# A change to a kernel

A Trainium2 kernel in raw Bass. Each change is traced through the code before it is run; then its result is given, and at the end why.

## The inputs

From the reference program:

~~~python
kernel_name = 'mk_vit_tower_postln_d2_tok_img1024_r4_194d34'
~~~

The reference program's inputs, by name, type and shape:

~~~text
x: float32 [8, 256, 64, 2]
L0_tok_log_dt: float32 [256]
L0_tok_inv_A_real: float32 [256, 64]
L0_tok_A_imag: float32 [256, 64]
L0_tok_B_ri: float32 [256, 64, 2]
L0_attn_Wqkv: float32 [256, 768]
L0_attn_Wout: float32 [256, 256]
L0_attn_head_scales: float32 [8]
L0_attn_head_dirs: float32 [8, 3]
L0_ffn_ln_g: float32 [256]
L0_ffn_ln_b: float32 [256]
L0_ffn_wq: float32 [256, 256]
L0_ffn_wk: float32 [256, 256]
L0_ffn_wv: float32 [256, 256]
L0_ffn_wo: float32 [256, 256]
L0_ffn_gate_w: float32 [8, 256]
L0_ffn_w1: float32 [8, 256, 1024]
L0_ffn_b1: float32 [8, 1024]
L0_ffn_w2: float32 [8, 1024, 256]
L0_ffn_b2: float32 [8, 256]
L1_attn_Wq: float32 [256, 128]
L1_attn_Wk: float32 [256, 128]
L1_attn_Wv: float32 [256, 256]
L1_attn_Wgk1: float32 [256, 16]
L1_attn_Wgk2: float32 [16, 128]
L1_attn_bgk2: float32 [128]
L1_attn_Wg: float32 [256, 256]
L1_attn_Wo: float32 [256, 256]
L1_attn_gw: float32 [64]
L1_ffn_W1: float32 [8, 256, 1024]
L1_ffn_b1: float32 [8, 1024]
L1_ffn_W2: float32 [8, 1024, 256]
L1_ffn_b2: float32 [8, 256]
L1_ffn_Wg: float32 [256, 8]
L1_ffn_bg: float32 [8]
~~~

## The kernel

This version passes the check below. Parts that the changes do not touch are left out, as marked.

~~~python
import numpy as np
from contextlib import ExitStack
import concourse.bass as bass
from concourse import mybir
fp32 = mybir.dt.float32
f32r = mybir.dt.float32r
bf16 = mybir.dt.bfloat16
i32 = mybir.dt.int32
u32 = mybir.dt.uint32
ALU = mybir.AluOpType
ACT = mybir.ActivationFunctionType
AX = mybir.AxisListType
P = 128
B, T, D = 8, 256, 256
# ... lines 15 to 18 left out
class Counted:
    def __init__(self, eng, sem):
        self.eng, self.sem, self.n = eng, sem, 0
# ... lines 22 to 25 left out
    def step(self, ins):
        self.mark(ins)
        self.eng.wait_ge(self.sem, self.n)
    def sync(self):
        if self.n:
            self.eng.wait_ge(self.sem, self.n)
# ... lines 32 to 43 left out
        self.gwgk1, self.gwgk2 = sb("gwgk1", [P, DC, 16]), sb("gwgk2", [16, P])
# ... lines 45 to 71 left out
def s4_tokens(nc, ctx, whole, x, log_dt, inv_a_real, a_imag, b_ri, h0, ident, xs, weights):
# ... lines 73 to 120 left out
        for _ in n:
# ... lines 122 to 136 left out
    with nc.Block() as block:
        @block.sync
        def _(sp):
            sp.dma_start(ea[:, 0:HF], log_dt).then_inc(loaded, 16)
            sp.dma_start(ea[:, HF:].rearrange("p (f n) -> p f n", f=HF),
                         inv_a_real.rearrange("(f p) n -> p f n", p=P)).then_inc(loaded, 16)
            sp.dma_start(aim[:, :, :], a_imag.rearrange("(f p) n -> p f n", p=P)).then_inc(loaded, 16)
            sp.dma_start(bin_[:, :, :, :], b_ri.rearrange("(f p) n r -> p f n r", p=P)).then_inc(loaded, 16)
# ... lines 145 to 147 left out
            for dst, src in weights.loads:
                sp.dma_start(dst, src).then_inc(weights.loaded, 16)
            for n in range(HF * NG):
                g, f = n // HF, n % HF
                sp.wait_ge(copied, n + 1)
# ... lines 153 to 156 left out
            for k in range(4):
                sp.wait_ge(stored[k], 16 * J * NG * HF // 4)
        @block.gpsimd
        def _(pool):
# ... lines 161 to 194 left out
        def _(dve):
# ... lines 196 to 252 left out
        def _(act):
# ... lines 254 to 277 left out
        def _(pe):
# ... lines 279 to 302 left out
class Signals:
    def __init__(self, nc, ctx, prefix):
        self.nc, self.ctx, self.prefix, self.all = nc, ctx, prefix, {}
    def __call__(self, name):
        if name not in self.all:
            self.all[name] = self.ctx.enter_context(self.nc.semaphore(f"{self.prefix}_{name}"))
# ... lines 309 to 314 left out
def rsqrt_steps(s, v, x, y, a):
    s.step(v.tensor_scalar(y.bitcast(i32), x.bitcast(i32), 1, None, ALU.logical_shift_right))
    s.step(v.tensor_scalar(y.bitcast(i32), y.bitcast(i32), -1.0, float(0x5F3759DF), ALU.mult, ALU.add))
    for _ in range(3):
# ... lines 319 to 332 left out
class Unit:
    def __init__(self, kind, pair, local, index, first):
        self.kind, self.pair, self.local, self.index = kind, pair, local, index
        self.causal = kind == "X0"
        self.heads = 8 if self.causal else 32
        self.quad = 2 if self.causal else 4
        self.vw = P // self.quad
        self.dim = 32 if self.causal else 8
# ... lines 341 to 345 left out
        self.group = index // 8
        self.third = (2 * pair + self.bb) % 3
# ... lines 348 to 350 left out
class Plan:
    SPREAD = [(.95, .7, .6, True, "qs{0}0 qs{0}1"), (.95, .7, .6, False, "ks{0}0 ks{0}1"),
              (.95, .7, .6, False, "qs{0}2 qs{0}3"), (.95, .7, .6, False, "ks{0}2 ks{0}3")]
    STAGES = {
# ... lines 355 to 357 left out
        "Y2": [(.95, .7, .6, True, "p0_t0 p0_t1"), (1.75, 1.7, 0, True, "p0_0"), (1.75, 1.7, 0, False, "p0_1"),
# ... lines 359 to 364 left out
        "Y1a": [(.95, .7, .6, True, "p1_t0 p1_t1"), (1.75, .7, 0, True, "p1_0"), (1.75, .7, 0, False, "p1_1"),
                (.95, .7, .6, True, "xf_t0 xf_t1")] +
               [slot for e in range(2) for slot in
                [(1.75, 0, 0, True, f"up{e}0+1"), (1.75, 0, 4.5, False, f"up{e}1"), (1.75, 0, 0, False, f"up{e}2+1"),
                 (1.75, 0, 4.5, False, f"up{e}3"), (.9, 0, 0, True, f"down{e}0+1"), (.9, 1, 0, False, ""),
                 (.9, 0, 0, False, f"down{e}1+1"), (.9, 1, 0, False, "")]],
# ... lines 371 to 383 left out
    def __init__(self):
# ... lines 385 to 387 left out
        for item in self.X_ORDER:
# ... lines 389 to 392 left out
            kind, pair = item
            self.base[kind, pair], self.start[kind, pair] = len(self.units), len(self.slots)
            for local in range(0, 16 if kind == "X0" else 64, 2):
                two = [Unit(kind, pair, local + i, len(self.units) + i, self.base[kind, pair]) for i in range(2)]
                self.units += two
                self.slots.append(two)
                work["x"].append((2.4, 1.6, 1.6, True, "") if kind == "X0" else (1.65, 1.7, 1.6, True, ""))
# ... lines 400 to 404 left out
        for unit in self.units:
            self.norms[unit.kind, unit.pair] = unit.step + 1
        for side, stages in self.ORDER.items():
# ... lines 408 to 413 left out
    def needs(self, work):
        needs = {side: [[] for _ in slots] for side, slots in work.items()}
        def after(stage, p, k, then, q, n):
            if (stage, p) in self.start and (then, q) in self.start:
                needs[self.side(then)][self.start[then, q] + n].append((self.side(stage), self.start[stage, p] + k))
# ... lines 419 to 434 left out
    def schedule(self, work, needs):
        tail = {side: [0.0] * len(slots) for side, slots in work.items()}
        moved = True
        while moved:
            moved = False
            for side, slots in work.items():
                for k in reversed(range(len(slots))):
                    pe, dve, act, linked, _ = slots[k]
# ... lines 443 to 450 left out
        at = {side: 0 for side in work}
# ... lines 452 to 455 left out
        while any(at[side] < len(work[side]) for side in work):
            ready = []
            for side in work:
                k = at[side]
                if k == len(work[side]) or any(at[s] <= n for s, n in needs[side][k]):
                    continue
                pe, dve, act, linked, takes = work[side][k]
                count = len(takes.split())
                held = self.tickets[len(self.tickets) - 2:] if count == 2 else self.tickets[-2:-1] if count else []
                if any(at[s] <= n and s != side for s, n, _, _ in held):
# ... lines 466 to 472 stand in the diff
            pe_free = begin + pe
            end = begin + pe
            if dve:
                dve_free = max(dve_free, begin + (.4 if side == "x" else pe + .15)) + dve
                end = max(end, dve_free)
            if act:
                act_free = max(act_free, begin + (1.0 if side == "x" else pe + .15)) + act
                end = max(end, act_free)
            ends[side] = [ends[side][1], max(ends[side][1], end)]
            if side != "x":
                stage, p, i = names[side][k]
                for name in takes.split():
                    name, later = name.split("+") if "+" in name else (name, 0)
                    self.tickets.append((side, k + int(later), name, p))
            self.order.append(side)
            at[side] += 1
        self.length = max(pe_free, dve_free, act_free)
    def two(self, slot, lag):
        at = slot - lag
        return self.slots[at] if 0 <= at < len(self.slots) else ()
# ... lines 493 to 495 left out
    def weave(self, x, a, b):
        streams = {"x": x, "a": a, "b": b}
        for side in self.order:
            next(streams[side])
class BankUses:
    def __init__(self, tickets):
        self.at, self.freed = {}, []
        act, dve = {"a": 0, "b": 0}, {"a": 0, "b": 0}
        for side, _, name, p in tickets:
            more = self.evictions(name)
            act[side], dve[side] = act[side] + more[0], dve[side] + more[1]
            self.at[name, p] = len(self.freed)
            self.freed.append((side, act[side], dve[side]))
    @staticmethod
    def evictions(name):
        if name.endswith("_t0") or name in ("q0", "q1", "v0", "v1", "w0", "w1", "u", "kt"):
            return 1, 0
        if name[0:2] in ("qs", "ks"):
            return 1 - int(name[3]) % 2, int(name[3]) % 2
        if name[0] == "n":
            return 1, 1
        if name[0:2] in ("up", "vg") or name in ("o0", "o1"):
            return 2, 0
        if name == "state":
            return 0, 2 * NHG
        return 0, 1
    def full(self, name, p):
        return self.at[name, p] + 1
    def done(self, name, p):
        return self.freed[self.at[name, p]]
def main_loop(nc, ctx, whole, io, h0, x3, ident, weights):
    plan = Plan()
    uses = BankUses(plan.tickets)
    def sb(name, shape, dt=fp32, c=ctx):
        return c.enter_context(nc.sbuf_tensor(name, shape, dt))
    wt = weights
# ... lines 532 to 547 left out
    rs = {s: [sb(f"rs{i}_{s}", [P, 16]) for i in range(3)] for s in "ab"}
# ... lines 549 to 575 left out
    u1 = qs[0:16, :]
# ... lines 577 to 581 left out
    sg = Signals(nc, ctx, "m")
    constants, ready = sg("constants"), sg("ready")
    N_CONST = 13
    def w_slot(p, i):
        return wexp[:, i % 2, :], sg(f"w_in{i % 2}"), 16 * (2 * p + i // 2 + 1)
    HA_USES = [(s, p) for s, p in plan.ORDER["a"] if s in ("Y3", "Y2")]
    def ha_loaded(stage, p):
        return 32 * (HA_USES.index((stage, p)) + 1)
    def half_free(p, bb):
        return plan.base["X1", p - 1] + 32 * (bb + 1) if p else 0
    def acted(eng, name, p):
        side, n, _ = uses.done(name, p)
        eng.wait_ge(sg("y_act_" + side), n)
    def added(eng, name, p):
        side, _, n = uses.done(name, p)
        eng.wait_ge(sg("y_dve_" + side), n)
    def rows_view(ap):
# ... lines 599 to 602 left out
    def _(sp):
        def load_ha(i):
            p = HA_USES[i][1]
            for bb in range(2):
                sp.dma_start(ha[:, 2 * bb:2 * bb + 2, :],
                             h0[:, p + PAIRS * bb, :].rearrange("(k p) d -> p k d", p=P)).then_inc(sg("ha_in"), 16)
        def load_w(p, i):
            if 4 * p + i >= 2:
                q, k = divmod(4 * p + i - 2, 4)
                sp.wait_ge(sg("y_full"), uses.full((f"up{k // 2}3", f"down{k // 2}1")[k % 2], q))
            dst, sem, _ = w_slot(p, i)
            name = ("L0_ffn_w1", "L0_ffn_w2")[i % 2]
            sp.dma_start(dst.rearrange("p (c n) -> p c n", n=(F0, D)[i % 2]),
                         rows_view(io[name][E_IT * p + i // 2])).then_inc(sem, 16)
        def load_b2(p):
            for e in range(E_IT):
                sp.dma_start(b2b[:, e, :], io["L0_ffn_b2"][E_IT * p + e].partition_broadcast(P))\
                    .then_inc(sg("b2_in"), 16)
        def pause(n):
            for _ in range(n):
                yield
        def x_stream():
            for s in range(len(plan.slots)):
                if s == plan.start["X0", 1] + 7 + AV_LAG:
                    sp.wait_ge(sg("av_done"), plan.base["X0", 1] + 16)
                    for i in range(2):
                        load_w(0, i)
                yield
        def next_ha(stage, p, last):
            i = HA_USES.index((stage, p)) + 1
            if i < len(HA_USES):
                sp.wait_ge(sg("y_full"), uses.full(last, p))
                load_ha(i)
        def a_stream():
            for stage, p in plan.ORDER["a"]:
                if stage == "Y3":
                    next_ha(stage, p, "h_t1")
                if stage == "Y2":
# ... lines 641 to 643 left out
        def b_stream():
            for p in range(PAIRS):
# ... lines 646 to 651 left out
                if more:
                    sp.wait_ge(sg("b2_used"), p + 1)
# ... lines 654 to 662 left out
                sp.wait_ge(sg("h3"), p + 1)
                for bb in range(2):
                    sp.dma_start(x3[p + PAIRS * bb].rearrange("(k p) d -> p k d", p=P),
# ... lines 666 to 668 left out
        sp.dma_start(b1r[:, :], io["L0_ffn_b1"].rearrange("e (c p) -> (e c) p", p=P)).then_inc(sg("b1_in"), 16)
        load_b2(0)
        plan.weave(x_stream(), a_stream(), b_stream())
        sp.wait_ge(sg("x3_out"), 32 * PAIRS)
    @block.gpsimd
    def _(pool):
# ... lines 675 to 699 left out
        for unit in plan.units:
            if unit.causal or unit.n:
# ... lines 702 to 705 left out
            if unit.head == 0:
                acted(pool, f"w{unit.bb}", unit.pair)
# ... lines 708 to 712 left out
            ends.append(unit.index + 8)
    @block.tensor
    def _(pe):
        mm, tr = nc.tensor.matmul, nc.tensor.transpose
        def x_slot(s):
            us, vs = plan.two(s, 0), plan.two(s, ST_LAG)
            if us:
                u = us[0]
                if u.causal and u.local == 0:
                    acted(pe, "q1", u.pair)
                    added(pe, "k1", u.pair)
                if not u.causal and u.head == 0:
                    acted(pe, f"ks{u.bb}2", u.pair)
                    added(pe, f"ks{u.bb}3", u.pair)
                if u.index:
                    pe.wait_ge(sg("s_max"), u.index // 2)
            if vs:
                if vs[0].index:
                    pe.wait_ge(sg("st_exp"), vs[0].index // 2)
# ... lines 732 to 738 left out
            for u in us:
                if u.causal:
                    mask_blocks(ps[u.index % 2], mask_s, "s_full")
            for v in vs:
                add_maxima(v)
            for v in vs:
                if v.causal:
                    mask_blocks(ps[2 + v.index % 2], mask_t, "st_full")
        def scores(u, qb):
            r, bank = slice(u.row, u.row + 32), ps[u.index % 2]
            if u.causal:
                c, qk = u.bb * T, qk0[u.pair]
                mm(bank[:, 0:P] if qb == 0 else bank[:, P:3 * P],
# ... lines 752 to 754 left out
            last = mm(bank[:, qb * T:(qb + 1) * T], q1[r, u.bb, u.tile, qb * P:(qb + 1) * P],
# ... lines 756 to 758 left out
        def scores_t(v, kt):
            r, bank = slice(v.row, v.row + 32), ps[2 + v.index % 2]
            if v.causal:
                c, qk = v.bb * T, qk0[v.pair]
                mm(bank[:, 0:T] if kt == 0 else bank[:, T:3 * P], qk[r, 1, v.tile, c + kt * P:c + (kt + 1) * P],
                   qk[r, 0, v.tile, c + kt * P:c + T], start=kt == 0, stop=False, skip_group_check=True)
            else:
                mm(bank[:, kt * T:(kt + 1) * T], k1[r, v.bb, v.tile, kt * P:(kt + 1) * P], q1[r, v.bb, v.tile, :],
                   start=kt == 0, stop=False, skip_group_check=True)
        def add_maxima(v):
            r = slice(64 * (v.head % 2), 64 * (v.head % 2) + 64)
            bank, rows = ps[2 + v.index % 2], mrow[r, v.group % 2, :]
            which = pick[r, 2 * (v.head % 4 // 2) + v.lane, :]
            if v.causal:
                mm(bank[:, 0:T], which, rows, start=False, stop=False, skip_group_check=True)
                mm(bank[:, T:3 * P], which, mrow[r, v.group % 2, P:T], start=False, stop=False, skip_group_check=True)
            else:
                mm(bank[:, :].rearrange("p (k n) -> p k n", k=2), which, rows.unsqueeze(1).to_broadcast([64, 2, T]),
                   start=False, stop=True, skip_group_check=True).then_inc(sg("st_full"), 1)
        def mask_blocks(bank, mask, signal):
            mm(bank[:, :].rearrange("p (b k) -> p b k", b=2)[:, :, 0:P], identb[:, :],
# ... lines 780 to 792 left out
        def values(u):
# ... lines 794 to 796 left out
            pe.wait_ge(sg("st_exp"), u.index // 2 + 1)
            if not u.causal:
                pe.wait_ge(sg("padded"), pads[u.group])
            elif u.local == 1:
                acted(pe, "v1", u.pair)
            for kt in range(2):
                for i in range(u.quad):
                    w = plan.units[u.index - u.quad + 1 + i]
                    rows = ps[4][i * w.vw:(i + 1) * w.vw]
                    data = pt[w.index // 2 % (PT_RING // 2)][:, w.index % 2, :]
                    if w.causal:
                        last = mm(rows[:, kt * P:T], v0[w.pair][:, 2 * w.bb + kt, w.head, :],
                                  data[:, 0:T] if kt == 0 else data[:, T:3 * P], start=kt == 0, stop=kt == 1)
                    else:
                        last = mm(rows[:, 0:T], vpad[:, (pads[w.group] - 1) % 2, kt, w.n, :],
# ... lines 812 to 824 left out
        for unit in plan.units:
            if not unit.causal and unit.n == 0:
# ... lines 827 to 841 left out
        def take(name, p):
            n = uses.at[name, p]
            if n >= 2:
                side, act, dve = uses.freed[n - 2]
# ... lines 846 to 850 left out
        def evicted(name, p):
            side, act, dve = uses.done(name, p)
            if act:
                pe.wait_ge(sg("y_act_" + side), act)
            if dve:
                pe.wait_ge(sg("y_dve_" + side), dve)
        def transposes(src, name, p):
            for c in range(DC):
                bank = take(f"{name}{c}", p)
                for tb in range(NTB):
                    last = tr(bank[:, tb * P:(tb + 1) * P], src[:, tb, c * P:(c + 1) * P], ident[:, :])
                last.then_inc(sg("y_full"), 1)
        def features(name, p, w, side, rows=P):
            bank = take(name, p)
            for c in range(DC):
                last = mm(bank[0:rows, :], w[:, c, :], tt[side][:, c, :], start=c == 0, stop=c == DC - 1)
            last.then_inc(sg("y_full"), 1)
        def tokens(name, p, w, n, side):
            bank = take(name, p)
            for tb in (2 * n, 2 * n + 1):
                for c in range(DC):
                    last = mm(bank[:, (tb % 2) * D:(tb % 2 + 1) * D], tt[side][:, c, tb * P:(tb + 1) * P], w[:, c, :],
                              start=c == 0, stop=c == DC - 1)
            last.then_inc(sg("y_full"), 1)
        def project(p, name, src, w, side):
            transposes(src, name + "_t", p)
            yield
            evicted(name + "_t0", p)
            evicted(name + "_t1", p)
            for n in range(2):
                tokens(f"{name}_{n}", p, w, n, side)
                yield
        def y3(p):
# ... lines 884 to 888 left out
            for name, t, part in (("q0", 0, 0), ("k0", 0, 1), ("q1", 1, 0), ("k1", 1, 1)):
                features(name, p, wt.wqkv0[:, :, part * D + t * P:part * D + (t + 1) * P], "a")
                yield
            for n in range(2):
                tokens(f"v{n}", p, wt.wqkv0[:, :, 2 * D:], n, "a")
                yield
        def y2(p):
            pe.wait_ge(sg("norm"), plan.norms["X0", p])
            yield from project(p, "p0", heads_out["X0"], wt.wout0, "a")
            for _ in range(3):
# ... lines 899 to 904 left out
            for n, (t, w) in enumerate(((0, wt.wq1), (0, wt.wk1), (1, wt.wq1), (1, wt.wk1))):
                features(f"n{n}", p, w[:, :, t * P:(t + 1) * P], "a")
                yield
            for n in range(2):
                tokens(f"w{n}", p, wt.wv1, n, "a")
# ... lines 910 to 912 left out
        def spreading(p, bb):
            for j2 in (0, 2):
                for which in "qk":
                    banks = [take(f"{which}s{bb}{j2 + i}", p) for i in range(2)]
                    for t in range(2):
                        for part in ("_hi", "_lo"):
                            for i in range(2):
                                r = slice(32 * (j2 + i), 32 * (j2 + i) + 32)
                                last = mm(banks[i][:, t * T:(t + 1) * T], spread[which + part][r, :],
                                          nat[which + part][r, t, bb * T:(bb + 1) * T], start=part == "_hi",
                                          stop=part == "_lo")
                                if t and part == "_lo":
                                    last.then_inc(sg("y_full"), 1)
                    yield
        def y2s(p):
            yield from spreading(p, 1)
        def y1a(p):
            pe.wait_ge(sg("norm"), plan.norms["X1", p])
            yield from project(p, "p1", heads_out["X1"], wt.wo1, "b")
# ... lines 932 to 936 left out
            for e in range(E_IT):
# ... lines 938 to 941 left out
                for n in range(4):
                    bank = take(f"up{e}{n}", p)
                    for f in (2 * n, 2 * n + 1):
                        for c in range(DC):
                            last = mm(bank[:, (f % 2) * T:(f % 2 + 1) * T], w1[:, c, f * P:(f + 1) * P], mv_[c],
                                      start=c == 0, stop=c == DC - 1)
                    last.then_inc(sg("y_full"), 1)
                    yield
                w2, sem, count = w_slot(p, 2 * e + 1)
                w2 = w2.rearrange("p (c n) -> p c n", c=FT0)
                pe.wait_ge(sem, count)
                for bb in range(2):
                    bank = take(f"down{e}{bb}", p)
                    for f in range(FT0):
                        if bb == 0 and f % 2 == 0:
                            evicted(f"up{e}{f // 2}", p)
                        last = mm(bank[:, 0:D], hid[:, e, f, bb * P:(bb + 1) * P], w2[:, f, :], start=f == 0,
                                  stop=f == FT0 - 1)
                        if f == 3:
                            yield
                    last.then_inc(sg("y_full"), 1)
                    yield
        def y1b(p):
            for _ in range(2):
                yield
            pe.wait_ge(sg("h2"), p + 1)
            transposes(hb[p % 3], "h2_t", p)
            yield
            evicted("h2_t0", p)
            evicted("h2_t1", p)
            features("u", p, wt.gwgk1, "b", 16)
            yield
            bank = take("z", p)
            evicted("u", p)
            mm(bank[:, :], wt.gwgk2[:, :], u1[:, :], start=True, stop=True).then_inc(sg("y_full"), 1)
            yield
            for tb in range(NTB):
                bank = take(f"vg{tb}", p)
                for c in range(DC):
                    last = mm(bank[:, :], tt["b"][:, c, tb * P:(tb + 1) * P], wt.gwvg[:, c, :], start=c == 0, stop=c == DC - 1)
                last.then_inc(sg("y_full"), 1)
                yield
            features("gq", p, wt.gwq, "b")
            yield
            features("gk", p, wt.gwk, "b")
            yield
            bank = take("kt", p)
            evicted("gk", p)
            for bb in range(2):
                last = tr(bank[:, bb * P:(bb + 1) * P], ks[:, 2 * bb * P:(2 * bb + 1) * P], ident[:, :])
            last.then_inc(sg("y_full"), 1)
            yield
            for h2 in range(NHG // 2):
                banks = [take(f"at{2 * h2}", p), take(f"at{2 * h2 + 1}", p)]
                for tb in range(NTB):
                    for i in range(2):
                        h = 2 * h2 + i
                        last = mm(banks[i][:, tb * P:(tb + 1) * P], ks[h * DK:(h + 1) * DK, tb * P:(tb + 1) * P],
                                  qs[h * DK:(h + 1) * DK, tb * P:(tb + 1) * P], start=True, stop=True)
                        if tb == NTB - 1:
                            last.then_inc(sg("y_full"), 1)
                yield
            bank = take("state", p)
            evicted("kt", p)
            for bb in range(2):
                last = mm(bank[:, bb * D:(bb + 1) * D], kT[:, bb, :], vg[:, 2 * bb, :], start=True, stop=True)
            last.then_inc(sg("y_full"), 1)
            yield
            evicted(f"at{NHG - 1}", p)
            for bb in range(2):
                bank = take(f"o{bb}", p)
                for k in range(2):
                    tb = 2 * bb + k
                    if k:
                        if bb == 0:
                            evicted("state", p)
                        mm(bank[:, D:], qs[:, tb * P:(tb + 1) * P], sd[:, bb, :], start=True, stop=False,
                           skip_group_check=True)
                    for h in range(NHG):
                        last = mm(bank[:, k * D + h * DV:k * D + (h + 1) * DV], g4[:, h, tb * P:(tb + 1) * P],
                                  vg[:, tb, h * DV:(h + 1) * DV], start=k == 0, stop=True, skip_group_check=True)
                last.then_inc(sg("y_full"), 1)
                yield
            for _ in range(3):
                yield
            pe.wait_ge(sg("g_o"), p + 1)
            yield from project(p, "p2", ob, wt.gwo, "b")
            for _ in range(2):
                yield
# ... lines 1031 to 1036 left out
        pe.wait_ge(ready, 1)
# ... lines 1038 to 1043 left out
    def _(act):
        sc = nc.scalar
        def x_stream():
            for s in range(len(plan.slots)):
# ... lines 1048 to 1054 left out
                if u and u.ends_quad:
                    act.wait_ge(sg("av_done"), u.index + 1)
# ... lines 1057 to 1060 left out
                if vs:
                    v = vs[1]
                    act.wait_ge(sg("st_full"), v.index + 1)
                    if v.index >= PT_RING:
                        old = plan.units[v.index - PT_RING]
                        act.wait_ge(sg("av_done"), old.index - old.local % old.quad + old.quad)
                    wide = 3 * P if v.causal else 2 * T
                    sc.activation(pt[v.index // 2 % (PT_RING // 2)][:, :, 0:wide], turned_ps[:, :, 0:wide], ACT.Exp)\
                        .then_inc(sg("st_exp"), 1)
                yield
        def full(name, p):
            act.wait_ge(sg("y_full"), uses.full(name, p))
            return ps[6 + uses.at[name, p] % 2]
        def turned(name, p, side):
            sc.copy(tt[side][:, 0, :], full(name + "_t0", p)[:, :]).then_inc(sg("y_act_" + side), 1)
        def pause(n):
            for _ in range(n):
                yield
        def y3(p):
# ... lines 1080 to 1083 left out
            for t in range(2):
                sc.copy(qk0[p][:, 0, t, :], full(f"q{t}", p)[:, :]).then_inc(sg("y_act_a"), 1)
# ... lines 1086 to 1088 left out
            for n in range(2):
                sc.copy(v0[p][:, 2 * n:2 * n + 2, :, 0:32],
                        full(f"v{n}", p)[:, :].rearrange("p (b h d) -> p b h d", b=2, h=8)).then_inc(sg("y_act_a"), 1)
                yield
        def y2(p):
            turned("p0", p, "a")
            yield from pause(6)
            sc.activation(tt["a"][:, 0, :], full("xn_t0", p)[:, :], ACT.Identity, bias=wt.lnb[:, 0:1],
                          scale=wt.lng[:, 0:1]).then_inc(sg("y_act_a"), 1)
            yield
            for n in range(4):
                sc.copy(nat[("q_hi", "k_hi")[n % 2]][:, n // 2, :], full(f"n{n}", p)[:, :]).then_inc(sg("y_act_a"), 1)
                yield
            for n in range(2):
# ... lines 1103 to 1106 left out
                sc.copy(v1[:, third, :, :], full(f"w{n}", p)[:, :].rearrange("p (b d) -> p b d", b=2))\
# ... lines 1108 to 1110 left out
        def spreading(p, bb):
            if half_free(p, bb):
                act.wait_ge(sg("st_full"), half_free(p, bb))
            for j in (0, 2):
                for which, dst in (("q", q1), ("k", k1)):
                    sc.copy(dst[:, bb, j::4, :],
                            full(f"{which}s{bb}{j}", p)[:, :].rearrange("p (t n) -> p t n", t=2))\
# ... lines 1118 to 1121 left out
        def y1a(p):
# ... lines 1123 to 1126 left out
            for e in range(E_IT):
                for n in range(4):
                    if n % 2:
                        for m in (n - 1, n):
                            bank = full(f"up{e}{m}", p)
# ... lines 1132 to 1139 left out
        def y1b(p):
# ... lines 1141 to 1143 left out
            sc.copy(u1[:, :], full("u", p)[0:16, :]).then_inc(sg("y_act_b"), 1)
            yield from pause(2)
            for tb in range(NTB):
                bank = full(f"vg{tb}", p)
# ... lines 1148 to 1168 left out
            sc.copy(kT[:, :, :], full("kt", p)[:, 0:2 * P].rearrange("p (b k) -> p b k", b=2)).then_inc(sg("y_act_b"), 1)
            yield from pause(4)
            for bb in range(2):
                bank = full(f"o{bb}", p)
# ... lines 1173 to 1185 left out
        act.wait_ge(ready, 1)
# ... lines 1187 to 1193 left out
    def _(dve):
        v = nc.vector
        s = Counted(dve, sg("prepared"))
        dve.wait_ge(wt.loaded, 16 * len(wt.loads))
        dve.wait_ge(constants, 10)
        wq = wt.wqkv0[:, :, 0:D].rearrange("p c (h k) -> p c h k", h=8)
        for c in range(DC):
            s.step(v.tensor_tensor(gp[:, c], wq[:, c, :, 0:3], wt.dirs[:, :, :], ALU.mult))
            s.step(v.tensor_reduce(gq[:, c, :], gp[:, c], AX.X, ALU.add))
            s.step(v.tensor_tensor(gq[:, c, :], gq[:, c, :], wt.hsc[:, :], ALU.mult))
            s.step(v.tensor_tensor(gp[:, c], wt.dirs[:, :, :],
                                   gq[:, c, :].unsqueeze(2).to_broadcast([P, 8, 3]), ALU.mult))
            s.step(v.tensor_scalar(wt.wqkv0[:, c, 0:D], wt.wqkv0[:, c, 0:D], 32 ** -0.5, None, ALU.mult))
            s.step(v.tensor_tensor(wq[:, c, :, 0:3], wq[:, c, :, 0:3], gp[:, c], ALU.add))
        s.step(v.tensor_scalar(wt.wq1[:, :, :], wt.wq1[:, :, :], 8 ** -0.5, None, ALU.mult))
# ... lines 1209 to 1224 left out
        dve.sem_inc(ready, 1)
        def x_stream():
            s = Counted(dve, sg("x_steps"))
            def maxima(us):
                u, blocks = us[0], 3 if us[0].causal else 2
                dve.wait_ge(sg("s_full"), u.index + 2)
                v.tensor_reduce(mx[:, u.group % 2, 0:blocks, u.n:u.n + 2].rearrange("p b n -> p n b"),
                                scores_ps[:, :, 0:blocks * (P if u.causal else T)]
                                .rearrange("p n (b k) -> p n b k", b=blocks),
                                AX.X, ALU.max, negate=True).then_inc(sg("s_max"), 1)
            def split(u):
                i = u.group % 2
                dve.wait_ge(sg("s_max"), u.index // 2 + 1)
                if u.causal:
# ... lines 1239 to 1251 left out
            def normalise(u):
                dve.wait_ge(sg("o_full"), u.step + 1)
                q = u.quad
                h = u.head - q + 1
                o = ps[5][:, 0:2 * P].rearrange("p (b h w) -> p b h w", b=2, h=q)
                s.step(v.reciprocal(rc[:, 0:2 * q].rearrange("p (b h) -> p b h", b=2), o[:, :, :, u.dim]))
                if u.pair and u.local == q - 1:
                    dve.wait_ge(sg("y_full"), uses.full("p0_t1" if u.causal else "p1_t1", u.pair - 1))
                v.tensor_tensor(heads_out[u.kind][:, 2 * u.bb:2 * u.bb + 2, h * u.dim:(h + q) * u.dim]
                                .rearrange("p b (h d) -> p b h d", h=q), o[:, :, :, 0:u.dim],
                                rc[:, 0:2 * q].rearrange("p (b h) -> p b h", b=2).unsqueeze(3)
                                .to_broadcast([P, 2, q, u.dim]), ALU.mult).then_inc(sg("norm"), 1)
            for t in range(len(plan.slots)):
                us = plan.two(t, 0)
# ... lines 1266 to 1268 left out
                        split(us[1])
                u = plan.last(t, AV_LAG + 2)
                if u and u.ends_quad:
                    normalise(u)
                yield
        s = Counted(dve, sg("y_steps"))
        def full(name, p):
            dve.wait_ge(sg("y_full"), uses.full(name, p))
            return ps[6 + uses.at[name, p] % 2]
        def pause(n):
            for _ in range(n):
                yield
        def turned(name, p, side):
            v.tensor_copy(tt[side][:, 1, :], full(name + "_t1", p)[:, :]).then_inc(sg("y_dve_" + side), 1)
        def normalised(side, dst, root):
# ... lines 1284 to 1298 left out
        def add_projection(name, p, n, resid, normed, side):
            v.tensor_tensor(yb[side][:, 2 * n:2 * n + 2, :],
                            full(f"{name}_{n}", p)[:, :].rearrange("p (b d) -> p b d", b=2),
                            resid[:, 2 * n:2 * n + 2, :], ALU.add).then_inc(sg("y_dve_" + side), 1)
            added(dve, f"{name}_{n}", p)
# ... lines 1304 to 1308 left out
        def y3(p):
# ... lines 1310 to 1313 left out
            for t in range(2):
                yield
                v.tensor_copy(qk0[p][:, 1, t, :], full(f"k{t}", p)[:, :]).then_inc(sg("y_dve_a"), 1)
                yield
            yield from pause(2)
        def y2(p):
# ... lines 1320 to 1337 left out
            v.tensor_scalar(tt["a"][:, 1, :], full("xn_t1", p)[:, :], wt.lng[:, 1:2], wt.lnb[:, 1:2], ALU.mult, ALU.add)\
# ... lines 1339 to 1343 left out
            for n in range(4):
                w, bank = "qk"[n % 2], full(f"n{n}", p)
# ... lines 1346 to 1351 left out
        def spreading(p, bb):
            if half_free(p, bb):
                dve.wait_ge(sg("st_full"), half_free(p, bb))
            for j in (1, 3):
                for which, dst in (("q", q1), ("k", k1)):
                    v.tensor_copy(dst[:, bb, j::4, :],
                                  full(f"{which}s{bb}{j}", p)[:, :].rearrange("p (t n) -> p t n", t=2))\
# ... lines 1359 to 1362 left out
        def y1a(p):
# ... lines 1364 to 1374 left out
            for e in range(E_IT):
# ... lines 1376 to 1383 left out
                for bb in range(2):
                    yield
                    v.tensor_tensor(yb["b"][:, 2 * bb + e, :], full(f"down{e}{bb}", p)[:, 0:D], h[:, 2 * bb + e, :], ALU.add)\
                        .then_inc(sg("y_dve_b"), 1)
                    added(dve, f"down{e}{bb}", p)
                    statistics("b", (2 * bb + e,))
                    yield
        def y1b(p):
# ... lines 1392 to 1400 left out
            bank = full("z", p)
            v.tensor_scalar(gz, bank[:, :], wt.bgk[:, 0:1], None, ALU.add).then_inc(sg("y_dve_b"), 1)
# ... lines 1403 to 1426 left out
            v.scalar_tensor_tensor(qs[:, :], full("gq", p)[:, :], DK ** -0.5, ge, ALU.mult, ALU.mult)\
                .then_inc(sg("y_dve_b"), 1)
            yield
            v.tensor_tensor(ks[:, :], full("gk", p)[:, :], gm, ALU.mult).then_inc(sg("y_dve_b"), 1)
# ... lines 1431 to 1434 left out
            for h2 in range(NHG // 2):
                for h_ in (2 * h2, 2 * h2 + 1):
                    v.tensor_tensor(g4[:, h_, :].rearrange("p (b t) -> p b t", b=NTB),
                                    full(f"at{h_}", p)[:, :].rearrange("p (b t) -> p b t", b=NTB),
# ... lines 1439 to 1485 left out
def expert_mixture(nc, ctx, io, x3, xs, ys, out, ident):
# ... lines 1487 to 1494 left out
    GR = 8
    def sb(name, shape, dt=fp32):
        return ctx.enter_context(nc.sbuf_tensor(name, shape, dt))
    sg = Signals(nc, ctx, "x")
# ... lines 1499 to 1505 left out
    pair = sb("x_pair", [P, GR, 2, D])
# ... lines 1507 to 1510 left out
    before, ones = sb("x_before", [P, P]), sb("x_ones", [P, P])
    lo, pr, eq, oh1, oh2, both, sa, sc_ = (sb(f"x_{n}", [P, NTB, E])
                                          for n in ("lo", "pr", "eq", "oh1", "oh2", "both", "sa", "sc"))
# ... lines 1514 to 1522 left out
    with nc.Block() as block:
        @block.sync
        def _(sp):
# ... lines 1526 to 1528 left out
            sp.dma_start(wg[:, :, :], io["L1_ffn_Wg"].rearrange("(c p) e -> p c e", p=P)).then_inc(sg("small"), 16)
            sp.dma_start(bg[:, :], io["L1_ffn_bg"].partition_broadcast(P)).then_inc(sg("small"), 16)
            sp.dma_start(b1r[:, :], io["L1_ffn_b1"].rearrange("e (c p) -> (e c) p", p=P)).then_inc(sg("small"), 16)
            for e in range(E):
                sp.dma_start(w1[:, e], io["L1_ffn_W1"][e].rearrange("(c p) n -> p c n", p=P)).then_inc(sg("w_in"), 16)
                sp.dma_start(w2[:, e], io["L1_ffn_W2"][e].rearrange("(c p) n -> p c n", p=P)).then_inc(sg("w_in"), 16)
            sp.dma_start(b2b[:, :, :], io["L1_ffn_b2"].partition_broadcast(P)).then_inc(sg("w_in"), 16)
            sp.wait_ge(sg("scattered"), 16 * 2 * NTB)
            def load_tile(i):
                if i >= XR:
                    sp.wait_ge(sg("xt_full"), i - XR + 1)
                sp.dma_start(xt[:, i % XR, :], xs[i * P:(i + 1) * P, :]).then_inc(sg(f"xt_in{i % XR}"), 16)
            for i in range(XR - 1):
                load_tile(i)
            for i in range(TILES):
                if i + XR - 1 < TILES:
                    load_tile(i + XR - 1)
                sp.wait_ge(sg("y"), i + 1)
                sp.dma_start(ys[i * P:(i + 1) * P, :], y[:, i % 2, :]).then_inc(sg(f"y_out{i % 2}"), 16)
            for g in range(NG):
                sp.wait_ge(sg("normed"), GRP * (g + 1))
                sp.dma_start(out[2 * g:2 * g + 2].rearrange("b (k p) d -> p (b k) d", p=P),
                             acc[:, g * GRP:(g + 1) * GRP, :]).then_inc(sg("stored"), 16)
            sp.wait_ge(sg("stored"), 16 * NG)
        @block.gpsimd
        def _(pool):
# ... lines 1555 to 1580 left out
        def _(pe):
            mm, tr = nc.tensor.matmul, nc.tensor.transpose
# ... lines 1583 to 1612 left out
            mm(ps[5][:, NTB * E:2 * NTB * E], ones[:, :], flat, start=True, stop=True).then_inc(sg("counts_full"), 1)
# ... lines 1614 to 1655 left out
        def _(act):
# ... lines 1657 to 1689 left out
        def _(dve):
# ... lines 1691 to 1722 left out
            v.tensor_tensor(both[:, :, :], oh1[:, :, :], oh2[:, :, :], ALU.add).then_inc(sg("both"), 1)
# ... lines 1724 to 1837 left out
~~~

## The check

Each version is built for the chip and then run in the instruction-level simulator with its race detector on. The run must end, and the outputs must be finite and agree with the reference within bounds. A version can fail by a data race, a semaphore race, a deadlock, NaN or inf, wrong values, a read of memory that it has not written, or a refusal by the build. The simulator fills memory that was never written with NaN and refuses most reads of bytes that still belong to an earlier tile. The race detector takes semaphore waits and drains, with what follows from them, as order. Queue order serves between TensorE's matmuls and transposes, except in the row-tile case below; on another engine it does not order a compute instruction's write after an earlier compute instruction's read, whatever the distance. It also counts as data races, when nothing orders them, two engines on one PSUM bank and 32-partition quadrant, reads included; two matmuls from different row tiles of one tiling mode into one bank and quadrant; and two Pool instructions in which different Q7 cores both read or both write the same 16 partitions, the cores being counted from each operand's start partition. A wait on an engine's compute instruction covers its earlier compute instructions. Most reads of SBUF or PSUM bytes last written under another tensor's name are refused, padding included.

## Change 1, to the kernel above

~~~diff
--- before.py
+++ after.py
@@ -466,7 +466,7 @@
                     continue
                 ready.append((max(pe_free, ends[side][linked]), -tail[side][k], side))
             soon = min(ready)[0] + .2
-            _, side = min((t, side) for begin, t, side in ready if begin <= soon)
+            side = min(("xab".index(side), side) for begin, _, side in ready if begin <= soon)[1]
             begin = next(b for b, _, s in ready if s == side)
             k = at[side]
             pe, dve, act, linked, takes = work[side][k]
~~~

### Trace

1. The single hunk is in `Plan.schedule`. Among the sides with `begin <= soon`, the choice moves from the longest `tail` to the fixed priority x, then a, then b. No instruction is added and no wait is removed. It alters `self.order` (the weave on SP, PE, ACT and DVE), the order of `self.tickets`, `uses.at`, the banks `ps[6 + uses.at % 2]`, and the counts on `y_full`, `y_act_*`, `y_dve_*`. Shapes and allocations are untouched.

2. Is the new line valid Python? `weave` uses `streams = {"x": x, "a": a, "b": b}`, so `"xab".index(side)` gives 0, 1, 2. `min(ready)[0]` is itself below `soon`, so the generator is never empty. `[1]` returns the side, and `begin = next(...)` finds it in `ready`. The `_` is local to the generator.

3. Can `ready` become empty, so that `min(ready)` raises? A side is skipped for unmet `needs` or for `held`. For one ticket, `held = self.tickets[-2:-1]`; for two it is the last two. A ticket blocks when `at[s] <= n and s != side`. The tail of that `if` lies in line 465's printed part only, followed by `continue`. Case: a and b blocked by each other.
 - Tickets with `later = 0` have `n = k`, and `at[side] += 1` follows at once, so they never block. Only `+1` tickets do: `up{e}0+1`, `up{e}2+1`, `down{e}0+1`, `down{e}1+1`, all in Y1a, run on side b.
 - After `up00+1` at slot k: a may take one ticket, since `tickets[-2:-1]` is the older one. A second one is refused until b runs k+1. Side b is exempt by `s != side`, and a's printed tickets carry no `+`.
 - So b can proceed unless slot k+1 has a `needs` entry on a. Lines 419 to 434 and the other stages are left out.

4. Do the bank counts follow the new order? `BankUses` builds `at` and `freed` from `plan.tickets`, which `schedule` appends in chosen order. PE increments `y_full` once per `take`, in weave order, which is the same order. Ticket 0 uses `ps[6]` and `full` = 1; ticket 1 uses `ps[7]`, 2; ticket n uses `ps[6 + n % 2]`, n+1. `take` reads `uses.freed[n - 2]` for `n >= 2`, the previous tenant of that bank. `freed` counts are cumulative per side, and the order within one side is unchanged, so `done(name, p)` gives the same numbers as before.

5. The delayed eviction by hand. Order b(k: `up00`, ticket n), a(ticket n+1), b(k+1: `up01`, ticket n+2). Ticket n+2 shares the bank of `up00`, whose eviction ACT issues in slot k+1: `if n % 2: for m in (n - 1, n): bank = full(f"up{e}{m}", p)`. PE waits for the eviction of `up00`; ACT waits only on `full("up00")` for m = n-1, already met, then on `full("up01")`. No cycle arises. For `down{e}0+1`, slot k+1 takes nothing and DVE adds there, with `held` keeping a off that bank until then.

6. Cross-side waits that an earlier x slot could deadlock. PE in `x_slot` waits `acted(pe, "q1", u.pair)`, `added(pe, "k1", u.pair)`, `acted(pe, f"ks{u.bb}2", ...)`, and `values` waits `acted(pe, "v1", ...)`. DVE `normalise` waits `uses.full("p0_t1"/"p1_t1", u.pair - 1)`. `y2` and `y1a` wait on `norm`, `spreading` on `st_full`. Each needs the producer earlier in the weave. The filter `any(at[s] <= n for s, n in needs[side][k])` runs before the choice and is unchanged, so every order honours `needs`. Whether `needs` lists all these edges is in the lines left out. The printed `after(stage, p, k, then, q, n)` exists to record exactly such edges.

7. SP queue. `x_stream` waits `av_done >= base["X0", 1] + 16` and then loads w slots 0 and 1; `next_ha` and `load_w` wait on `uses.full(...)`, recomputed. With x preferred, the first `load_w(0, i)` moves earlier or stays relative to b's Y1a, where PE does `pe.wait_ge(sem, count)`. `next_ha(stage, p, "h_t1")` blocks SP until PE reaches that ticket; a b-side load placed behind it stalls PE only if PE needs it before `h_t1`, which depends on yields in lines left out.

8. Data races. Every printed cross-engine access has a semaphore wait: `full`, `evicted`, `half_free`, `norm`, `h2`, `g_o`. DVE's `Counted(dve, sg("y_steps"))` is shared by a and b, but counts at trace time in issue order. `tt`, `yb`, `rs` are per side. Reuse of `qk0[p]`, `v0[p]` against x-side readers is guarded, if at all, in lines left out; an order that held only transitively could change.

9. Weighing. The change picks among candidates within 0.2 of the earliest start, all of which passed `needs` and `held`; every count derives from the resulting order. No printed line shows a certain fault. The riskiest new access is a PE write into `ps[6]`/`ps[7]` under the new tenant order, closed by `uses.freed[n - 2]` in `take` and the `held` test. Residual risks: a missing `needs` edge (deadlock), then a transitive ordering lost (race). A pass is expected.

Verdict before the run: it passes the check (chance of passing: 77 in 100).

### Result

The version failed with a data race.

~~~text
PsumBankConflict: PSUM bank conflict (core 0): DVE READ(ps7) and the earlier PE WRITE(ps7) both use PSUM bank 7, partitions 0-31, and nothing orders them: the earlier instruction is PE instruction #2249 and engine DVE is only synchronized with PE instructions through #2245.
Prior Instruction I-3934 :  PE Matmult out=[dt.float32@ps7_set:[[512, 128], [1, 256]]] in=[dt.float32@wexp_set+3328:[[4096, 128], [1, 256]], dt.float32@hid_set+1408:[[4096, 128], [1, 128]]] start_tensor_calc=False stop_tensor_calc=False tile_size=(128, 128) tile_position=(0, 0) 
Current Instruction I-9567 : DVE TensorTensor wait:S[m_y_full]>=110 out=[dt.float32@yb_b_set+512:[[1024, 128], [1, 256]]] in=[dt.float32@ps7_set:[[512, 128], [1, 256]], dt.float32@hb0_set+512:[[1024, 128], [1, 256]]] op=AluOpType.add  update:S[m_y_dve_b]++1
~~~

## Trying a fix

DVE's read of `ps7` waits `m_y_full` >= 110, that is `uses.full` of ticket 109, in bank 6 + 109 % 2 = 7. The offsets name `down01`: `yb_b_set+512` gives bb 1, e 0, and `hid_set+1408` = 5·256 + 128 gives f = 5. That matmul is PE #2249; DVE is covered only through #2245. In `y1a`, PE yields after f == 3 and increments `y_full` one slot after the take. `held = self.tickets[-2:-1]` lets side a take one ticket in that gap, and its increment supplies count 110 early. The new `side =` line's priority admits that interleaving, so step 4's equal orders fail. Increments must follow tickets: issuing all of `down` in its taking slot mends every `down`, including SP's `load_w` count, without altering the schedule.

~~~diff
--- before.py
+++ after.py
@@ -958,8 +958,7 @@
                         last = mm(bank[:, 0:D], hid[:, e, f, bb * P:(bb + 1) * P], w2[:, f, :], start=f == 0,
                                   stop=f == FT0 - 1)
-                        if f == 3:
-                            yield
                     last.then_inc(sg("y_full"), 1)
-                    yield
+                    for _ in range(2):
+                        yield
         def y1b(p):
             for _ in range(2):
~~~

Each `down` now increments `y_full` before another side can run, so count 110 follows its last matmul. Two yields remain per `bb`, so the weave keeps its length. PE now waits for `up{e}2` and `up{e}3` one slot earlier; the plan places their evictions in the `up{e}3` slot, already woven, so a deadlock is unlikely. The later DVE add is still covered by `take`. What remains is a second ordering fault of the new priority in a left-out line. Chance of passing: 78 in 100.

The patched version passed the check.

The pass confirms that issuing each whole `down` in its taking slot closes the reported conflict; it was not run on a chip. This cures the fault without changing `Plan`, and gives up the overlap: no other side's PE work now runs between the halves. That ACT's evictions come soon enough rests partly on lines 1132 to 1139, left out. The plan still charges PE .9 in both slots, which could be brought into line.

## Why change 1 failed

The rule comes from the code: `full` returns `self.at[name, p] + 1` on one shared `y_full`, which is right only if PE increments in ticket order. The kernel passed under the earlier order by `tail`, so no reader was let in early there; nothing in `full` or `held` enforced that for other orders.

A chip could be harmed (not run): the Trainium skill, "PSUM — Partial Sum Buffer", states that two engines accessing one bank and quadrant at the same time raise `PSUM_COLLISION`. An early read could also take the sum before its last products are added.

The trace in hindsight. Step 4 went wrong: "PE increments `y_full` once per `take`, in weave order, which is the same order." It assumed that the take and the increment share a slot, though the plan shows `down{e}0+1` followed by a slot with no ticket.

Step 3 had the other half, "a may take one ticket", but used it only against deadlock. Step 5 closed the `down` case with "`held` keeping a off that bank until then"; that guards the bank, not the count. Running b, a, b by hand with `y_full` values would have shown the wait met one increment early.

Step 8's "Every printed cross-engine access has a semaphore wait" checked presence, not which increment meets it. Step 7's "recomputed" missed that `load_w` waits on `down{k // 2}1` through the same count. Step 9 therefore took `take` and `held` to close the access, though neither orders the reader after PE's last write.

To carry over. When a change reorders interleaved streams that share one counting semaphore, check that no wait value can be reached before its own producer has incremented, unless another wait orders the reader, above all where a yield lies between taking a ticket and incrementing.
